# A change to a kernel

A Trainium2 kernel in raw Bass. Each change is traced through the code before it is run; then its result is given, and at the end why.

## The inputs

From the reference program:

~~~python
kernel_name = 'mk_gnn_ffn_d4_gnn_r16_95bd05'
~~~

The reference program's inputs, by name, type and shape:

~~~text
x: float32 [3125, 256]
src: int32 [50000]
dst: int32 [50000]
edge_attr_256: float32 [50000, 256]
L0_gnn_W_lin: float32 [256, 256]
L0_gnn_b_lin: float32 [256]
L0_gnn_W_gat: float32 [256, 256]
L0_gnn_attn_l: float32 [8, 32]
L0_gnn_attn_r: float32 [8, 32]
L0_gnn_gat_bias: float32 [256]
L0_ffn_router_w: float32 [32, 256]
L0_ffn_router_b: float32 [32]
L0_ffn_W1: float32 [32, 256, 64]
L0_ffn_b1: float32 [32, 64]
L0_ffn_W2: float32 [32, 64, 256]
L0_ffn_b2: float32 [32, 256]
L1_gnn_W1: float32 [256, 256]
L1_gnn_b1: float32 [256]
L1_gnn_W2: float32 [256, 256]
L1_gnn_b2: float32 [256]
L1_gnn_W3: float32 [256, 256]
L1_gnn_b3: float32 [256]
L1_gnn_W4: float32 [8, 256]
L1_gnn_b4: float32 [8]
L1_gnn_W5: float32 [8, 256]
L1_gnn_b5: float32 [8]
L1_ffn_Wr: float32 [256, 8]
L1_ffn_br: float32 [8]
L1_ffn_W1: float32 [8, 256, 512]
L1_ffn_b1: float32 [8, 512]
L1_ffn_W2: float32 [8, 512, 256]
L1_ffn_b2: float32 [8, 256]
L1_ffn_gamma: float32 [256]
L1_ffn_beta: float32 [256]
L2_gnn_W1: float32 [4, 256, 512]
L2_gnn_b1: float32 [4, 512]
L2_gnn_bn1_gamma: float32 [4, 512]
L2_gnn_bn1_beta: float32 [4, 512]
L2_gnn_W2: float32 [4, 512, 256]
L2_gnn_b2: float32 [4, 256]
L2_gnn_bn2_gamma: float32 [4, 256]
L2_gnn_bn2_beta: float32 [4, 256]
L2_ffn_Wg: float32 [256, 8]
L2_ffn_bg: float32 [8]
L2_ffn_bias: float32 [8]
L2_ffn_W1: float32 [8, 256, 512]
L2_ffn_b1: float32 [8, 512]
L2_ffn_W2: float32 [8, 512, 256]
L2_ffn_b2: float32 [8, 256]
L3_gnn_W: float32 [256, 256]
L3_gnn_att_src: float32 [8, 32]
L3_gnn_att_dst: float32 [8, 32]
L3_gnn_bias: float32 [256]
L3_gnn_ln_gamma: float32 [256]
L3_gnn_ln_beta: float32 [256]
L3_ffn_attention_mask: float32 [8, 1, 1, 256]
L3_ffn_wr: float32 [256, 1]
L3_ffn_br: float32 [1]
L3_ffn_w1: float32 [256, 1024]
L3_ffn_b1: float32 [1024]
L3_ffn_w2: float32 [1024, 256]
L3_ffn_b2: float32 [256]
~~~

## The kernel

This version passes the check below. Parts that the changes do not touch are left out, as marked.

~~~python
from contextlib import ExitStack, contextmanager
import numpy as np
import concourse.bass as bass
from concourse import mybir
F32 = mybir.dt.float32
I32 = mybir.dt.int32
U32 = mybir.dt.uint32
BF16 = mybir.dt.bfloat16
U16 = mybir.dt.uint16
ALU = mybir.AluOpType
ACT = mybir.ActivationFunctionType
AX = mybir.AxisListType
ENGINE = mybir.EngineType
N, E, D = 3125, 50000, 256
P = 125
T = N // P
EP = 128
CS = -(-E // EP)
# ... lines 19 to 21 left out
QUAD = 4
RING = 64
LOOPS = CS // RING
S = -(-(CS + T - 1) // QUAD) * QUAD
TAIL = S - LOOPS * RING
BANKS = 8
RUNS = 16
RC = -(-CS // RUNS)
C = RUNS * RC
RUN = RC * EP
# ... lines 32 to 37 left out
EH = TH * H
WINDOW = 2 * 128 - H
EDGE_COLS = 512
# ... lines 41 to 46 left out
UNIT = 5
# ... lines 48 to 50 left out
STRIP_COLS = (T + 1) * STRIP
STRIP_SLOTS = 8
# ... lines 53 to 60 stand in the diff
class Tools:
    def __init__(self, steps, loads=()):
        self.steps, self.loads = steps, loads
class Steps:
    def __init__(self, eng, sem):
        self.eng, self.sem, self.n, self.i, self.per = eng, sem, 0, None, 0
# ... lines 67 to 73 left out
    def wait(self, n=None):
# ... lines 75 to 88 left out
class Stage:
    def __init__(self, nc, g, name):
        self.nc, self.g, self.name, self.ctx, self.taken = nc, g, name, ExitStack(), []
# ... lines 92 to 97 left out
    def sb(self, name, shape, dt=F32):
        return self.ctx.enter_context(self.nc.sbuf_tensor(f"{self.name}_{name}", shape, dt))
# ... lines 100 to 105 left out
    def sems(self, name, n):
        return [self.sem(f"{name}{i}") for i in range(n)]
    def gathers(self, n, count, first=0):
        numbers = range(first, first + n)
        got = [self.g.gather_sems[i] for i in numbers], [self.g.gathered[i] for i in numbers]
        for k, i in enumerate(numbers):
            self.g.gathered[i] += 16 * (count[k] if isinstance(count, list) else count)
        return got
    def dram(self, name, shape, dt=F32):
        return self.nc.dram_tensor(f"{self.name}_{name}", shape, dt, kind="Internal").ap()
# ... lines 116 to 186 left out
        first = st.sb("first", [1, CS])
# ... lines 188 to 223 left out
        x_in, small_in, win_in, rows_in = st.sem("x_in"), st.sem("small_in"), st.sem("win_in"), st.gathers(4, 1)[0]
        tabs_out, tabs_in, made = st.sem("tabs_out"), st.sem("tabs_in"), st.sem("made")
        spread_first, summed, dv, steps_known = st.sem("spread_first"), st.sem("summed"), st.sem("dv"), st.sem("steps_known")
# ... lines 227 to 399 left out
def norm_stats(nc, g, name, values=None):
# ... lines 401 to 428 left out
            def _(act):
                act.wait_ge(var_ready, 1)
                act.activation(sd[:], var[:], ACT.Sqrt, bias=eps[:]).then_inc(sd_ready, 1)
def sum_rows(nc, g, name, table, acc):
    with Stage(nc, g, name) as st:
        rows = st.sb("rows", [EP, RING, D])
        hot, part = hots(nc, g, st)
        landed, hot_ready, summed, added = (st.sem(n) for n in ("landed", "hot_ready", "summed", "added"))
        rows_in, before = ring_gathers(st)
        with st.block() as block:
            @block.gpsimd
            def _(pool):
                gather_chunks(pool, g, table, rows, rows_in, summed)
            @block.sync
            def _(sp):
                def quad(s, j):
                    if chunks_in(s, j):
                        wait_for_rows(sp, rows_in, before, s, j)
                        sp.sem_inc(landed, chunks_in(s, j))
                for_quads(sp, quad)
            @block.vector
            def _(v):
                v.sem_inc(added, BANKS)
                for_quads_ahead(v, lambda s, j: make_hot(v, g, hot, s, j, hot_ready),
                                lambda s, j: add_parts(nc, v, g, acc, part, D, s, j, summed, added))
            @block.tensor
            def _(pe):
                multiply_steps(nc, pe, g, hot, part, rows, D, hot_ready, added, landed, summed)
# ... lines 457 to 466 left out
        acc = st0.sb("acc", [P, T, D])
        ring = st0.sb("ring", [128, UNITS_HELD, 3, UNIT * P])
# ... lines 469 to 481 left out
                def _(sp):
                    load_layer(sp, A, 0, w1, w2, cols, w_in)
                    for q in range(UNITS_HELD):
                        load_adjacency(sp, g, adj, ring, 0, 0, q)
                    sp.wait_ge(w_in, 48)
# ... lines 487 to 546 left out
        summed, turn_ready, z_done, z_out = (st.sem(n) for n in ("summed", "turn_ready", "z_done", "z_out"))
# ... lines 548 to 671 left out
        hid_ready, turned, put = (st.sem(n) for n in ("hid_ready", "turned", "put"))
# ... lines 673 to 706 left out
def to_first_edges(pool, g, ready, by, values, done):
    for t in range(T):
# ... lines 709 to 715 stand in the diff
            firsts = st.sb("firsts", [EP, C, H])
            block_in = st.sb("block_in", [EP, 4, RUNS * H])
            tp = [st.ps(f"tp{j}", [128, 512]) for j in range(4)]
            firsts_in, block_ready, turned, put, gated = (st.sem(n) for n in ("firsts_in", "block_ready", "turned", "put", "gated"))
            by_run = firsts[:].rearrange("p (r c) h -> p c r h", r=RUNS)
            with st.block() as block:
# ... lines 722 to 727 stand in the diff
                    for c in range(RC):
# ... lines 729 to 734 stand in the diff
                        pe.wait_ge(block_ready, c + 1)
                        if c >= 4:
                            pe.wait_ge(put, c - 3)
                        pe.transpose(tp[c % 4][:, 0:EP], block_in[:, c % 4, :], g.ident[0:EP, 0:EP]).then_inc(turned, 1)
                @block.vector
                def _(v):
                    v.tensor_scalar(gate[:], g.border[:], -1.0, 1.0, ALU.mult, ALU.add).then_inc(gated, 1)
                    for c in range(RC):
                        v.wait_ge(turned, c + 1)
# ... lines 744 to 751 stand in the diff
        hot = st.sb("hot", [P, AHEAD, 2, BC])
# ... lines 753 to 755 left out
        hot_ready, looked_up, picked, added, put, mixed, extra_in = (
            st.sem(n) for n in ("hot_ready", "looked_up", "picked", "added", "put", "mixed", "extra_in"))
        places_in = st.sems("places_in", LOADS)
        ring.rows_in, ring.before = ring_gathers(st)
        more = st.sb("more", [128, RUN]) if extra is not None else None
        with st.block() as block:
            @block.sync
            def _(sp):
                if extra is not None:
                    sp.dma_start(more[:], extra).then_inc(extra_in, 16)
# ... lines 766 to 772 left out
            def _(pool):
                if extra is not None:
# ... lines 775 to 780 stand in the diff
                    n, j = u // GROUP, u % GROUP
# ... lines 782 to 812 left out
            def _(pe):
# ... lines 814 to 820 left out
                def add_tiles(u):
# ... lines 822 to 825 left out
                    pe.matmul(joined[b % 2][:, 0:BC], g.of_head[0:EH, (RUNS - 1 - r) * H:(RUNS - 1 - r) * H + 128], pick[:, u % AHEAD, :],
                              start=(r == 0), stop=(r == RUNS - 1)).then_inc(added, 1)
                look_up(0)
                for u in range(UNITS_ALL):
# ... lines 830 to 836 stand in the diff
        rows = st.sb("rows", [1, 4, 128])
# ... lines 838 to 842 left out
        first = st.sb("first", [128, RUN]) if out_b is None else None
        ways = [(out_f[:], gate[:, 0:RUN], values[:])]
        ends_at = [out_f[:, RUN - 1:RUN]]
        if out_b is None:
            ends_at = [first[:, RUN - 1:RUN]]
        else:
            ways.append((out_b[:, ::-1], gate[:, RUN:0:-1], values[:, ::-1]))
# ... lines 850 to 855 stand in the diff
                for n, has in enumerate((g.has_border, g.has_border_back)):
                    if op == "max":
                        q.mark(v.tensor_scalar(gates[:, n:n + 1], has[:], -BIG, None, ALU.mult))
# ... lines 859 to 883 left out
            def _(pe):
                pe.wait_ge(ends, 1)
                for n, end in enumerate(ends_at):
                    for m, c in enumerate((end, gates[:, n:n + 1])):
                        pe.transpose(rp[0:1, (2 * n + m) * 128:(2 * n + m + 1) * 128], c, g.ident[:]).then_inc(turned, 1)
# ... lines 889 to 913 stand in the diff
                q.mark(v.scalar_tensor_tensor(logit[:], logit[:], slope, logit[:], ALU.mult, ALU.max))
            q.wait()
        def second(v, q):
# ... lines 917 to 921 left out
        def third(v, q):
            q.then(v.tensor_scalar(gate[:], g.border[:], -1.0, 1.0, ALU.mult, ALU.add))
        def fourth(v, q):
            q.then(v.tensor_tensor(fwd[:], fwd[:], bwd[:], ALU.add))
# ... lines 926 to 944 stand in the diff
                        if m >= 4:
                            pe.wait_ge(put, m - 3)
                        pe.transpose(tp[m % 4][:, 0:128], x[:, c * EP:(c + 1) * EP], g.ident[:]).then_inc(turned, 1)
                @block.vector
                def _(v):
# ... lines 950 to 953 left out
                    if mean is not None:
# ... lines 955 to 967 stand in the diff
            st.sem(n) for n in ("hot_ready", "weight_ready", "msg_ready", "summed", "added"))
        cleared = st.sem("cleared")
        if edge is not None:
            feats_t, result, kept_in = edge
            ef = st.sb("ef", [128, SLOTS, KD, EDGE_COLS])
            own = st.ps("own", [128, 512])
            ef_in = st.sems("ef_in", SLOTS)
            projected, own_put, own_out = st.sem("projected"), st.sem("own_put"), st.sem("own_out")
            ef_v = feats_t.rearrange("(k p) e -> p k e", p=128)
        with st.block() as block:
            @block.scalar
            def _(act):
# ... lines 980 to 984 left out
                for c in range(0, CS, QUAD):
# ... lines 986 to 989 left out
                    if c >= RING:
                        act.wait_ge(summed, c + n - 1 - RING + T)
                    act.activation(rows[:, c % RING:c % RING + n, D:], weight[:, c:c + n, :], ACT.Copy).then_inc(weight_ready, 1)
                if edge is not None:
                    for b in range(put, LOOPS + 1):
# ... lines 995 to 1001 stand in the diff
                def step(s, j):
                    make_hot(v, g, hot, s, j, hot_ready)
# ... lines 1004 to 1010 stand in the diff
# ... lines 1011 to 1016 left out
            def _(pe):
                def project(s, j):
# ... lines 1019 to 1023 left out
                    else:
                        pe.wait_ge(ef_in[slot], s * (16 * QUADS // SLOTS // RING) + 16 * (q // SLOTS + 1))
                        units = [(q, 0, EDGE_COLS)]
                    if q == 0:
                        pe.wait_ge(own_put, LOOPS if isinstance(s, int) else s // RING)
                    for r, lo, n in units:
                        for k in range(KD):
                            mm = pe.matmul(own[:, 0:n], g.edge_proj[:, k, (RUNS - 1 - r) * H:(RUNS - 1 - r) * H + 128], ef[:, slot, k, lo:lo + n],
                                           start=(r == 0 and k == 0), stop=(r == RUNS - 1 and k == KD - 1))
                    mm.then_inc(projected, 1)
# ... lines 1034 to 1051 stand in the diff
                    sp.dma_start(result[:, LOOPS * EDGE_COLS:], kept_in[:, LOOPS * EDGE_COLS:]).then_inc(own_out, 16)
                    sp.wait_ge(own_out, 32)
def attention_in(nc, g, name, lin, w, att, feat, ends, table, el):
    with Stage(nc, g, name) as st:
# ... lines 1056 to 1071 left out
        kept = st.sem("kept")
        (sent,), (before,) = st.gathers(1, T)
# ... lines 1074 to 1091 left out
            def _(pool):
                to_first_edges(pool, g, ends_ready, 2, ends[:, :, H:], sent)
# ... lines 1094 to 1177 left out
def gat(nc, g, A):
    norm_stats(nc, g, "gat_norm")
    with Stage(nc, g, "gat") as st0:
# ... lines 1181 to 1198 stand in the diff
            z = st.sb("z", [P, GRP, D])
# ... lines 1200 to 1202 left out
                def _(sp):
                    sp.dma_start(bias[:], spread(A["L0_gnn_gat_bias"])).then_inc(b_in, 16)
# ... lines 1205 to 1216 left out
def gat_loops(nc, g, A):
    norm_stats(nc, g, "loops_norm")
    with Stage(nc, g, "loops") as st0:
        table = st0.dram("table", (N, D))
        el = st0.sb("el", [P, 2, EH])
        ends = st0.sb("ends", [P, T, 2 * H])
        with Stage(nc, g, "loops_feat") as st:
            feat = st.sb("feat", [P, T, D])
            attention_in(nc, g, "loops_in", None, A["L3_gnn_W"],
                         [a.rearrange("h d -> (h d)") for a in (A["L3_gnn_att_src"], A["L3_gnn_att_dst"])], feat, ends, table, el)
# ... lines 1227 to 1238 stand in the diff
            own, most, edge_scale, own_scale, den = (st.sb(n, [P, T, H]) for n in ("own", "most", "edge_scale", "own_scale", "den"))
# ... lines 1240 to 1242 left out
            with st.block() as block:
                @block.sync
                def _(sp):
                    sp.dma_start(bias[:], spread(A["L3_gnn_bias"])).then_inc(b_in, 16)
                    for t in range(0, T, GRP):
                        sp.dma_start(feat[:, t:t + GRP, :], table.rearrange("(t p) d -> p t d", p=P)[:, t:t + GRP, :]).then_inc(feat_in, 16)
                @block.scalar
                def _(act):
                    act.wait_ge(before_exp, 1)
                    act.activation(edge_scale[:], edge_scale[:], ACT.Exp).then_inc(exps, 1)
                    act.activation(own_scale[:], own_scale[:], ACT.Exp).then_inc(exps, 1)
# ... lines 1254 to 1280 left out
def add_normed(nc, g, name, values, gamma, beta):
    with Stage(nc, g, name) as st:
# ... lines 1283 to 1285 left out
        with st.block() as block:
            @block.sync
            def _(sp):
                sp.dma_start(gb[:, 0, :], spread(gamma)).then_inc(c_in, 16)
                sp.dma_start(gb[:, 1, :], spread(beta)).then_inc(c_in, 16)
            @block.vector
            def _(v):
                q = Steps(v, dv)
                v.wait_ge(c_in, 32)
                with q.loop(T // GRP, GRP + 3) as i:
                    x = g.x[:, at(i, GRP), :]
                    for j in range(GRP):
                        t = i * GRP + j
                        q.mark(v.tensor_scalar(z[:, j, :], values[:, bass.ds(t, 1), 0:D].rearrange("p t d -> p (t d)"), g.mean[:, bass.ds(t, 1)],
                                               g.rstd[:, bass.ds(t, 1)], ALU.subtract, ALU.mult))
                    q.wait()
# ... lines 1302 to 1310 stand in the diff
        own_in = st.sems("own_in", RING // 2 // QUAD)
# ... lines 1312 to 1314 left out
        with st.block() as block:
            @block.scalar
            def _(act):
                for c in range(0, CS, QUAD):
                    n = min(QUAD, CS - c)
                    if c >= RING:
                        act.wait_ge(summed, c + n - 1 - RING + T)
                    act.activation(rows[:, c % RING:c % RING + n, D], mean[:, c:c + n], ACT.Copy).then_inc(msg_ready, 1)
                    for k in range(c, c + n):
                        act.wait_ge(mixed, k + 1)
# ... lines 1325 to 1345 stand in the diff
                        v.tensor_tensor(rows[:, k:k + n, 0:D], rows[:, k:k + n, 0:D], own[:, k % OWN:k % OWN + n, :], ALU.add).then_inc(mixed, n)
# ... lines 1347 to 1351 left out
            def _(pe):
                def quad(s, j):
                    for k, slot in enumerate(load_steps(nc, ENGINE.PE, g.slot_of, s + j, QUAD, RING - 1), j):
# ... lines 1355 to 1361 left out
                        pe.matmul(part[k % BANKS][:, 0:D + 1], hot[:, k % BANKS, :], rows[:, bass.ds(slot, 1), :].rearrange("p a d -> p (a d)"),
                                  start=True, stop=True).then_inc(summed, 1)
                for_quads(pe, quad)
def edge_gat(nc, g, A):
    norm_stats(nc, g, "edge_norm")
    with Stage(nc, g, "edge") as st0:
# ... lines 1368 to 1385 stand in the diff
        w1 = st.sb("w1", [128, KD, D])
# ... lines 1387 to 1393 left out
        rows = st.sb("rows", [P, T, D])
# ... lines 1395 to 1399 left out
        w_in, made, proj_done, proj_ready, dv, normed, x_turned, x_t_ready, kept, e_done, e_out, out = (
            st.sem(n) for n in ("w_in", "made", "proj_done", "proj_ready", "dv", "normed", "x_turned", "x_t_ready", "kept", "e_done", "e_out", "out"))
        (sent,), (before,) = st.gathers(1, T)
# ... lines 1403 to 1419 left out
            def _(pool):
                to_first_edges(pool, g, e_out, 1, ends[:, :, H:], sent)
# ... lines 1422 to 1493 left out
        w_in, normed, turned, x_t_ready, done, taken, own_put, alone_put, bent, x_added, dv = (
            st.sem(n) for n in ("w_in", "normed", "turned", "x_t_ready", "done", "taken", "own_put", "alone_put", "bent", "x_added", "dv"))
# ... lines 1496 to 1498 left out
            def _(sp):
                sp.dma_start(w23[:, :, 0:D], A["L1_gnn_W2_t"].rearrange("(k p) n -> p k n", p=128)).then_inc(w_in, 16)
                sp.dma_start(w23[:, :, D:], A["L1_gnn_W3_t"].rearrange("(k p) n -> p k n", p=128)).then_inc(w_in, 16)
                sp.dma_start(w1[:], A["L1_gnn_W1_t"].rearrange("(k p) n -> p k n", p=128)).then_inc(w_in, 16)
                for n, v in enumerate((A["L1_gnn_b2"], A["L1_gnn_b3"], A["L1_gnn_b1"])):
                    sp.dma_start(b[:, n, :], spread(v)).then_inc(w_in, 16)
# ... lines 1505 to 1578 left out
        w_in, normed, turned, part_ready, kept, done, out = (
            st.sem(n) for n in ("w_in", "normed", "turned", "part_ready", "kept", "done", "out"))
        with st.block() as block:
            @block.sync
            def _(sp):
                if heads is not None:
                    sp.dma_start(w[:], heads).then_inc(w_in, 16)
                    sp.dma_start(b[:], spread(bias)).then_inc(w_in, 16)
# ... lines 1587 to 1639 left out
        hid_done, hid_ready, taken, put, dv = (st.sem(n) for n in ("hid_done", "hid_ready", "taken", "put", "dv"))
# ... lines 1641 to 1700 left out
        w_in, normed, turned, turn_ready, kept, done, out = (
            st.sem(n) for n in ("w_in", "normed", "turned", "turn_ready", "kept", "done", "out"))
# ... lines 1703 to 1764 left out
        dv, waited, gap_ready, exp_ready = (st.sem(n) for n in ("dv", "waited", "gap_ready", "exp_ready"))
# ... lines 1766 to 1799 left out
                def _(act):
                    act.wait_ge(gap_ready, 1)
                    act.activation(share[:, :, 1], share[:, :, 1], ACT.Exp).then_inc(exp_ready, 1)
# ... lines 1803 to 1807 left out
        before = st.sb("before", [P, P])
# ... lines 1809 to 1811 left out
        gate = st.sb("gate", [P, experts, T])
# ... lines 1813 to 1826 left out
        made, ready, counted, dv = (st.sem(n) for n in ("made", "ready", "counted", "dv"))
        with st.block() as block:
            @block.gpsimd
            def _(pool):
                pool.iota(pid[:], pattern=[[0, 1]], base=0, channel_multiplier=1, allow_small_or_imprecise_dtypes=True).then_inc(made, 1)
                pool.iota(starts[:], pattern=[[P, T]], base=0, channel_multiplier=0, allow_small_or_imprecise_dtypes=True).then_inc(made, 1)
                pool.iota(number[:], pattern=[[BODY_TILES, SEAT_BODIES], [1, 4]], base=0, channel_multiplier=0,
                          allow_small_or_imprecise_dtypes=True).then_inc(made, 1)
                pool.memset(ones[:], 1.0).then_inc(made, 1)
# ... lines 1836 to 1899 left out
            rows = st1.sb("rows", [P, T, D])
            logit = st1.sb("logit", [P, T, experts])
# ... lines 1902 to 1912 left out
                    def _(pool):
                        for n in range(top):
                            for t in range(T):
                                pool.indirect_dma_start(out=g.seats, out_offset=bass.IndirectOffsetOnAxis(ap=seat[:, n, t:t + 1], axis=0),
                                                        in_=rows[:, t, :], in_offset=None).then_inc(sent, 16)
                    @block.sync
                    def _(sp):
                        sp.wait_ge(g.weights_in, g.weights_due)
                        sp.wait_ge(sent, before + 16 * top * T)
        expert_tiles(nc, g, f"{name}_ffn", expert_of, w1s, b1s, w2s, b2s, results, experts, hidden, HM, FB)
        seats_back(nc, g, f"{name}_back", seat, share, results, top, relu)
def expert_tiles(nc, g, name, expert_of, w1s, b1s, w2s, b2s, results, experts, hidden, HM, FB):
    BT = BODY_TILES
    with Stage(nc, g, name) as st:
        rows = st.sb("rows", [P, BT, D])
# ... lines 1928 to 1934 left out
        rows_in, y_out = st.sems("rows_in", BT), st.sems("y_out", BT)
# ... lines 1936 to 1943 left out
                def load(s, j):
                    sp.dma_start(rows[:, j:j + 1, :], by_tile[0][:, bass.ds(s + j, 1), :]).then_inc(rows_in[j], 16)
# ... lines 1946 to 2017 left out
def seats_back(nc, g, name, seat, share, results, top, relu):
    PLACES = 8
    with Stage(nc, g, name) as st:
        rows = st.sb("rows", [P, PLACES, D])
        added = st.sem("added")
        order = [(t, n) for t in range(T) for n in range(top)]
        rows_in, before = st.gathers(PLACES, [len(order[j::PLACES]) for j in range(PLACES)])
        with st.block() as block:
            @block.gpsimd
            def _(pool):
                for m, (t, n) in enumerate(order):
                    if m >= PLACES:
                        pool.wait_ge(added, m - PLACES + 1)
                    pool.indirect_dma_start(out=rows[:, m % PLACES, :], out_offset=None, in_=results,
                                            in_offset=bass.IndirectOffsetOnAxis(ap=seat[:, n, t:t + 1], axis=0)).then_inc(rows_in[m % PLACES], 16)
# ... lines 2033 to 2066 left out
            mean = st.sb("mean", [128, KD])
# ... lines 2068 to 2080 left out
            sp_ = st.ps("sp", [128, 512])
# ... lines 2082 to 2103 left out
                def _(act):
                    for n, x in enumerate((p, r, share)):
                        act.wait_ge(exp_in, n + 1)
                        act.activation(x[:], x[:], ACT.Exp).then_inc(exp_out, 1)
# ... lines 2108 to 2194 left out
        weight = st0.sb("weight", [P, T, 1])
        all_w = st0.sb("all_w", [P, N])
        y = st0.sb("y", [P, T, D])
        count = st0.sb("count", [P, 3, T])
        before = st0.sb("before", [P, P])
# ... lines 2200 to 2202 left out
            rows = st.sb("rows", [T, P])
# ... lines 2204 to 2208 left out
                def _(act):
                    act.dma_start(w1s[:], A["L3_ffn_w1"].rearrange("(k p) n -> p k n", p=128)).then_inc(w_in, 16)
                    act.dma_start(w2s[:], A["L3_ffn_w2"].rearrange("(f p) n -> p f n", p=128)).then_inc(w_in, 16)
                    act.dma_start(b1s[:], A["L3_ffn_b1_col"]).then_inc(w_in, 16)
                    act.dma_start(b2s[:], spread(A["L3_ffn_b2"])).then_inc(w_in, 16)
                    act.wait_ge(w_in, 64)
                @block.sync
                def _(sp):
                    sp.wait_ge(rows_ready, 1)
                    sp.dma_start(row_d.rearrange("(t p) -> t p", p=P), rows[:]).then_inc(row_out, 16)
                    sp.wait_ge(row_out, 16)
                    sp.dma_start(all_w[:], spread(row_d)).then_inc(row_in, 16)
                    sp.wait_ge(row_in, 16)
                @block.gpsimd
                def _(pool):
                    pool.iota(pid[:], pattern=[[0, 1]], base=0, channel_multiplier=1, allow_small_or_imprecise_dtypes=True).then_inc(made, 1)
                @block.tensor
                def _(pe):
                    pe.transpose(rp[:, 0:P], weight[:, :, 0], g.ident[0:P, 0:P]).then_inc(turned, 1)
# ... lines 2228 to 2274 left out
def chunks_in(s, j):
    if not isinstance(s, int):
# ... lines 2277 to 2283 stand in the diff
            pool.wait_ge(summed, min(c + QUAD - 1, CS - 1) - RING + T)
        pool.indirect_dma_start(out=rows[:, c % RING, 0:D], out_offset=None, in_=table,
                                in_offset=bass.IndirectOffsetOnAxis(ap=g.src_e[:, c:c + 1], axis=0),
                                ).then_inc(rows_in[c % RING // QUAD], 16)
def wait_for_rows(eng, rows_in, before, s, j):
    sem = j % RING // QUAD
    eng.wait_ge(rows_in[sem], (s + j // RING * RING) * (16 * QUAD // RING) + (before[sem] + 16 * chunks_in(s, j)))
# ... lines 2291 to 2296 left out
def add_parts(nc, v, g, acc, part, width, s, j, summed, added):
    held = len(part)
# ... lines 2299 to 2304 left out
def multiply_steps(nc, pe, g, hot, part, rows, width, hot_ready, added, ready, summed, then=None):
# ... lines 2306 to 2328 left out
def keep_source_ends(v, ready, count, ends, el, kept):
    v.wait_ge(ready, count)
    by_tile = el[:].rearrange("p k (t h) -> p k t h", h=H)
    v.memset(by_tile[:, 1, T // 2:, :], 0.0).then_inc(kept, 1)
    v.tensor_copy(by_tile[:, 0, :, :], ends[:, 0:T:2, 0:H]).then_inc(kept, 1)
    v.tensor_copy(by_tile[:, 1, 0:T // 2, :], ends[:, 1:T:2, 0:H]).then_inc(kept, 1)
    v.wait_ge(kept, 3)
class Ring:
# ... lines 2337 to 2342 stand in the diff
                                in_offset=bass.IndirectOffsetOnAxis(ap=g.src_e[:, c:c + 1], axis=0),
                                ).then_inc(ring.rows_in[c // QUAD], 16)
# ... lines 2345 to 2353 left out
def adjacency_steps(nc, g, A, lo_s, far_s, numbers, strip_of, end_of):
    J = 6
    PS = STRIP_STEPS // J
    with Stage(nc, g, "adj_steps") as st:
        first_i = st.sb("first_i", [1, CS], I32)
        first = st.sb("first", [1, CS])
# ... lines 2360 to 2373 left out
        count = st.sb("count", [EP, STRIP_COLS])
# ... lines 2375 to 2388 left out
        firsts_in, made, first_ready, spread_first, past_ready, summed, end_ready, end_turned = (
            st.sem(n) for n in ("firsts_in", "made", "first_ready", "spread_first", "past_ready", "summed", "end_ready", "end_turned"))
        steps_known, tabs_out, tabs_in, rows_ready, turned, put, dv = (
            st.sem(n) for n in ("steps_known", "tabs_out", "tabs_in", "rows_ready", "turned", "put", "dv"))
# ... lines 2393 to 2465 left out
                def keep(n, j, to):
                    v.wait_ge(turned, n * J + j + 1)
                    v.tensor_copy(to[:].rearrange("p (s j) -> p s j", j=J)[:, :, j], tp[(n * J + j) % 4][:, 0:PS]).then_inc(put, 1)
# ... lines 2469 to 2493 left out
def adjacency_counts(nc, g, adj, lo_s, far_s, numbers, strip_of, end_of):
    SETS, HALF, BODY = 4, STRIP_COLS // 2, 16
    PER_TILE, ACROSS = P // STRIP, STRIP_COLS // STRIP
    with Stage(nc, g, "adj_counts") as st:
# ... lines 2498 to 2504 left out
        put = st.sems("put", 2)
# ... lines 2506 to 2512 left out
        with st.block() as block:
# ... lines 2514 to 2542 left out
            def _(act):
                act.wait_ge(empty, 2)
                nothing = zeros[:].rearrange("p (b c) -> p b c", b=2)
                for w in range(STRIPS):
# ... lines 2547 to 2551 left out
                    held = part[:, w % SETS, :, 0:HALF]
# ... lines 2553 to 2557 left out
            def _(pool):
                for t in range(T):
                    pool.wait_ge(copied, PER_TILE * (t + 1))
                    own = tile[0:P, t % 2, t * P:(t + 1) * P]
                    pool.tensor_tensor(own, own, g.ident[0:P, 0:P], ALU.add).then_inc(mixed, 1)
            @block.sync
            def _(sp):
                for t in range(T):
                    sp.wait_ge(mixed, t + 1)
                    sp.dma_start(adj[t, :, :], tile[:, t % 2, 0:T * P]).then_inc(put[t % 2], 16)
                for n in range(2):
                    sp.wait_ge(put[n], 16 * len(range(n, T, 2)))
# ... lines 2570 to 2577 left out
def build(nc, A, out, layers):
    with ExitStack() as ctx:
# ... lines 2580 to 2586 left out
        def sb(name, shape, dt=F32):
            return ctx.enter_context(nc.sbuf_tensor(name, shape, dt))
# ... lines 2589 to 2592 left out
        g.src_e = sb("src_e", [EP, C], U32)
# ... lines 2594 to 2603 left out
        g.edge_proj = sb("edge_proj", [128, KD, WINDOW])
# ... lines 2605 to 2610 stand in the diff
        prepare(nc, g, A)
# ... lines 2612 to 2617 left out
                def _(sp):
                    out_tiles = out.rearrange("(t p) d -> p t d", p=P)
                    for t in range(0, T, GRP):
                        sp.dma_start(out_tiles[:, t:t + GRP, :], g.x[:, t:t + GRP, :]).then_inc(stored, 16)
                    sp.wait_ge(stored, 16 * (T // GRP))
# ... lines 2623 to 2635 left out
    rows = [np.concatenate(take([f"L2_gnn_{m}1{n}", f"L2_gnn_{m}2{n}"]), 2) for m, n in (("b", ""), ("bn", "_gamma"), ("bn", "_beta"))]
# ... lines 2637 to 2641 left out
    for n, rows in (("L0_ffn_b1", 64), ("L2_ffn_b1", 128), ("L3_ffn_b1", 128)):
# ... lines 2643 to 2652 left out
    A = {n: nc.dram_tensor(n + "_in", v.shape, mybir.dt.from_np(v.dtype), kind="ExternalInput").ap()
         for n, v in arrays.items()}
# ... lines 2655 to 2658 left out
~~~

## The check

Each version is built for the chip and then run in the instruction-level simulator with its race detector on. The run must end, and the outputs must be finite and agree with the reference within bounds. A version can fail by a data race, a semaphore race, a deadlock, NaN or inf, wrong values, a read of memory that it has not written, or a refusal by the build. The simulator fills memory that was never written with NaN and refuses most reads of bytes that still belong to an earlier tile. The race detector takes semaphore waits and drains, with what follows from them, as order. Queue order serves between TensorE's matmuls and transposes, except in the row-tile case below; on another engine it does not order a compute instruction's write after an earlier compute instruction's read, whatever the distance. It also counts as data races, when nothing orders them, two engines on one PSUM bank and 32-partition quadrant, reads included; two matmuls from different row tiles of one tiling mode into one bank and quadrant; and two Pool instructions in which different Q7 cores both read or both write the same 16 partitions, the cores being counted from each operand's start partition. A wait on an engine's compute instruction covers its earlier compute instructions. Most reads of SBUF or PSUM bytes last written under another tensor's name are refused, padding included.

## Change 1, to the kernel above

~~~diff
--- before.py
+++ after.py
@@ -53,8 +53,11 @@
 UNITS_HELD = T // UNIT
 BIG = 1e30
 EPS = 1e-5
+EARLY_AT = {c: m * QUAD for m, c in enumerate(range(RING, CS, 2 * QUAD))}
+EARLY_CHUNKS = [c for q in EARLY_AT for c in range(q, q + QUAD)]
 assert TAIL % QUAD == 0 and RUNS * H == 128 and RC % GRP == 0 and T % GRP == 0
 assert STRIP_STEPS >= CS + STRIPS - 1 and STRIPS <= 128
+assert EARLY_CHUNKS[-1] < CS and RING // QUAD % 2 == 0
 assert CS - LOOPS * RING < TAIL and T + 2 * QUAD < RING
 class Core:
     pass
@@ -709,7 +712,7 @@
         pool.wait_ge(ready, by * (t + 1))
         pool.indirect_dma_start(out=g.first_rows, out_offset=bass.IndirectOffsetOnAxis(ap=g.first_row[:, t:t + 1], axis=0),
                                 in_=values[:, t, :], in_offset=None).then_inc(done, 16)
-def edge_dst(nc, g, name, filled):
+def edge_dst(nc, g, name, filled, ahead):
     with Stage(nc, g, name) as st0:
         gate = st0.sb("gate", [128, RUN + 1])
         with Stage(nc, g, f"{name}_put") as st:
@@ -722,6 +725,9 @@
                 @block.sync
                 def _(sp):
                     sp.dma_start(firsts[:], g.first_rows[0:EPAD, :].rearrange("(p c) h -> p c h", p=EP)).then_inc(firsts_in, 16)
+                @block.gpsimd
+                def _(pool):
+                    ahead.gather(pool, 8)
                 @block.scalar
                 def _(act):
                     act.wait_ge(firsts_in, 16)
@@ -729,6 +735,7 @@
                         if c >= 4:
                             act.wait_ge(turned, c - 3)
                         act.activation(block_in[:, c % 4, :].rearrange("p (r h) -> p r h", h=H), by_run[:, c, :, :], ACT.Copy).then_inc(block_ready, 1)
+                    ahead.keep(act, 8)
                 @block.tensor
                 def _(pe):
                     for c in range(RC):
@@ -744,8 +751,8 @@
                         v.tensor_copy(filled[:, c * EP:(c + 1) * EP], tp[c % 4][:, 0:EP]).then_inc(put, 1)
                     v.wait_ge(gated, 1)
                     v.wait_ge(put, RC)
-        segment_scans(nc, g, f"{name}_fill", filled, gate, "add", filled, None)
-def edge_logits(nc, g, name, el, logit, table, ring, extra=None):
+        segment_scans(nc, g, f"{name}_fill", filled, gate, "add", filled, None, (ahead, 10))
+def edge_logits(nc, g, name, el, logit, table, ring, ahead, extra=None):
     UNITS_ALL, AHEAD, GROUP, LOADS = BLOCKS * RUNS, 3, 4, 3
     with Stage(nc, g, name) as st:
         places = st.sb("places", [P, LOADS, GROUP, 2, BC], BF16)
@@ -775,6 +782,10 @@
                     pool.wait_ge(extra_in, 16)
                     pool.tensor_tensor(logit[:], logit[:], more[:], ALU.add).then_inc(mixed, 1)
                 gather_first(pool, g, table, ring)
+                ahead.gather(pool, 115 if extra is not None else 125)
+            @block.scalar
+            def _(act):
+                ahead.keep(act, 115 if extra is not None else 125)
             @block.vector
             def _(v):
                 def make_hots(u):
@@ -830,7 +841,7 @@
                     if u + 1 < UNITS_ALL:
                         look_up(u + 1)
                     add_tiles(u)
-def segment_scans(nc, g, name, values, gate, op, out_f, out_b):
+def segment_scans(nc, g, name, values, gate, op, out_f, out_b, beside):
     inner, outer, empty = (ALU.add, ALU.max, -BIG) if op == "max" else (ALU.mult, ALU.add, 0.0)
     with Stage(nc, g, name) as st:
         gates = st.sb("gates", [128, 2])
@@ -850,6 +861,14 @@
             ends_at.append(out_b[:, 0:1])
         n_ways = len(ways)
         with st.block() as block:
+            @block.gpsimd
+            def _(pool):
+                ahead, count = beside
+                ahead.gather(pool, count)
+            @block.scalar
+            def _(act):
+                ahead, count = beside
+                ahead.keep(act, count)
             @block.vector
             def _(v):
                 q = Steps(v, dv)
@@ -889,25 +908,29 @@
                 pe.wait_ge(carried, 1)
                 for n in range(n_ways):
                     pe.matmul(cp[:, n:n + 1], carry[0:1, n, :], g.ones[0:1, :], start=True, stop=True).then_inc(spread_out, 1)
-def edge_weights(nc, g, name, logit, weight, slope=None, mean=None, top=False):
+def edge_weights(nc, g, name, logit, weight, ahead, slope=None, mean=None, top=False):
     with Stage(nc, g, name) as st0:
         gate = st0.sb("gate", [128, RUN + 1])
         fwd = st0.sb("fwd", [128, RUN])
         bwd = st0.sb("bwd", [128, RUN])
-        def step(tag, body):
+        def step(tag, body, count):
             with Stage(nc, g, f"{name}_{tag}") as st:
                 dv, before_exp, exps = st.sem("dv"), st.sem("before_exp"), st.sem("exps")
                 with st.block() as block:
+                    @block.gpsimd
+                    def _(pool):
+                        ahead.gather(pool, count)
                     @block.vector
                     def _(v):
                         q = Steps(v, dv)
                         body(v, q)
                         v.sem_inc(before_exp, 1)
-                    if tag == "exp":
-                        @block.scalar
-                        def _(act):
+                    @block.scalar
+                    def _(act):
+                        if tag == "exp":
                             act.wait_ge(before_exp, 1)
                             act.activation(logit[:], logit[:], ACT.Exp).then_inc(exps, 1)
+                        ahead.keep(act, count)
         def first(v, q):
             q.mark(v.tensor_scalar(gate[:], g.border[:], -BIG, None, ALU.mult))
             if slope is not None:
@@ -926,19 +949,25 @@
             q.then(v.tensor_tensor(fwd[:], fwd[:], logit[:], ALU.subtract))
             q.then(v.reciprocal(fwd[:], fwd[:]))
             q.then(v.tensor_tensor(logit[:], logit[:], fwd[:], ALU.mult))
-        step("leaky", first)
-        segment_scans(nc, g, f"{name}_max", logit, gate, "max", fwd, bwd)
-        step("exp", second)
+        step("leaky", first, 3)
+        segment_scans(nc, g, f"{name}_max", logit, gate, "max", fwd, bwd, (ahead, 15))
+        step("exp", second, 6)
         if mean is not None:
-            step("gates", third)
-            segment_scans(nc, g, f"{name}_sum", logit, gate, "add", fwd, bwd)
-            step("divide", fourth)
+            step("gates", third, 1)
+            segment_scans(nc, g, f"{name}_sum", logit, gate, "add", fwd, bwd, (ahead, 15))
+            step("divide", fourth, 12)
         with Stage(nc, g, f"{name}_turn") as st:
             tp = [st.ps(f"tp{j}", [EP, 512]) for j in range(4)]
             turned, put, dv = st.sem("turned"), st.sem("put"), st.sem("dv")
             blocks = [(x, n, c) for c in range(RC) for n, x in enumerate((logit, bwd) if top else (logit,))]
             wv = weight[:].rearrange("p (r c) w -> p c r w", r=RUNS)
             with st.block() as block:
+                @block.gpsimd
+                def _(pool):
+                    ahead.gather(pool, 8)
+                @block.scalar
+                def _(act):
+                    ahead.keep(act, 8)
                 @block.tensor
                 def _(pe):
                     for m, (x, n, c) in enumerate(blocks):
@@ -955,13 +984,14 @@
                         q = Steps(v, dv)
                         q.then(v.tensor_reduce(mean[:], weight[:], AX.X, ALU.add))
                         q.then(v.tensor_scalar(mean[:], mean[:], 1.0 / H, None, ALU.mult))
-def sum_heads(nc, g, name, table, ring, weight, acc, edge=None):
+def sum_heads(nc, g, name, ring, weight, acc, ahead, edge=None):
     WH = weight.shape[2]
     PARTS_HELD = BANKS // 2 if edge is not None else BANKS
     SLOTS, LAST = 4, RUN - LOOPS * EDGE_COLS
     QUADS = RING // QUAD
+    LEAD = 5
     with Stage(nc, g, name) as st:
-        rows, rows_in, before = ring.rows, ring.rows_in, ring.before
+        rows, loaded = ring.rows, st.sems("loaded", RING // QUAD // 2)
         hot = st.sb("hot", [EP, BANKS, P])
         part = [st.ps(f"part{j}", [P, 512]) for j in range(PARTS_HELD)]
         hot_ready, weight_ready, msg_ready, summed, added = (
@@ -995,7 +1025,7 @@
                         keep_own(b)
             @block.gpsimd
             def _(pool):
-                gather_chunks(pool, g, table, rows, rows_in, summed, RING)
+                ahead.gather_rest(pool, ring, summed)
             @block.vector
             def _(v):
                 by_head = "p c (h d) -> p c h d"
@@ -1004,7 +1034,7 @@
                     n = chunks_in(s, j)
                     if n:
                         v.wait_ge(weight_ready, chunks_by(s, j + n - 1) // QUAD if n == QUAD and not isinstance(s, int) else -(-chunks_by(s, j + n - 1) // QUAD))
-                        wait_for_rows(v, rows_in, before, s, j)
+                        ahead.wait_for_rows(v, loaded, ring, s, j)
                     if n:
                         k = j % RING
                         msg = rows[:, k:k + n, 0:D].rearrange(by_head, h=H)
@@ -1034,18 +1064,25 @@
                 if edge is not None:
                     pe.sem_inc(projected, SLOTS)
                 multiply_steps(nc, pe, g, hot, part, rows, D + WH, hot_ready, added, msg_ready, summed, project if edge is not None else None)
-            if edge is not None:
-                @block.sync
-                def _(sp):
-                    with sp.Fori(0, LOOPS) as i:
-                        for q in range(QUADS):
-                            sp.wait_ge(projected, i * QUADS + q + 1)
-                            sp.dma_start(ef[:, q % SLOTS, :, :], ef_v[:, :, bass.ds(i * EDGE_COLS + q * RUN, EDGE_COLS)]).then_inc(ef_in[q % SLOTS], 16)
-                    for q in range(RUNS // 2):
-                        sp.wait_ge(projected, LOOPS * QUADS + q + 1)
+            @block.sync
+            def _(sp):
+                def load_feats(n):
+                    q = n % QUADS
+                    sp.wait_ge(projected, n + 1)
+                    if n < LOOPS * QUADS:
+                        sp.dma_start(ef[:, n % SLOTS, :, :], ef_v[:, :, n // QUADS * EDGE_COLS + q * RUN:][:, :, 0:EDGE_COLS]).then_inc(ef_in[n % SLOTS], 16)
+                    else:
                         for a in range(2):
                             lo = (2 * q + a) * RUN + LOOPS * EDGE_COLS
-                            sp.dma_start(ef[:, q % SLOTS, :, a * LAST:(a + 1) * LAST], ef_v[:, :, lo:lo + LAST]).then_inc(ef_in[q % SLOTS], 16)
+                            sp.dma_start(ef[:, n % SLOTS, :, a * LAST:(a + 1) * LAST], ef_v[:, :, lo:lo + LAST]).then_inc(ef_in[n % SLOTS], 16)
+                ahead.all_kept(sp)
+                ahead.ready(sp, loaded, ring)
+                for n in range(LOOPS * QUADS + RUNS // 2):
+                    if edge is not None:
+                        load_feats(n)
+                    c = (n + LEAD) * QUAD
+                    ahead.load(sp, ring, c, summed, loaded)
+                if edge is not None:
                     sp.wait_ge(own_put, LOOPS)
                     sp.dma_start(result[:, 0:LOOPS * EDGE_COLS], kept_in[:, 0:LOOPS * EDGE_COLS]).then_inc(own_out, 16)
                     sp.wait_ge(own_put, LOOPS + 1)
@@ -1181,18 +1218,19 @@
         table = st0.dram("table", (N, D))
         logit = st0.sb("logit", [128, RUN])
         el = st0.sb("el", [P, 2, EH])
+        ahead = Ahead(g, st0, "gat", table)
         with Stage(nc, g, "gat_feat") as st:
             feat = st.sb("feat", [P, T, D])
             ends = st.sb("ends", [P, T, 2 * H])
             attention_in(nc, g, "gat_in", (A["L0_gnn_W_lin"], A["L0_gnn_b_lin"]), A["L0_gnn_W_gat"],
                          [a.rearrange("h d -> (h d)") for a in (A["L0_gnn_attn_l"], A["L0_gnn_attn_r"])], feat, ends, table, el)
-            edge_dst(nc, g, "gat_dst", logit)
+            edge_dst(nc, g, "gat_dst", logit, ahead)
         ring = Ring(nc, g, st0, "ring", D + H)
-        edge_logits(nc, g, "gat_logits", el, logit, table, ring)
+        edge_logits(nc, g, "gat_logits", el, logit, table, ring, ahead)
         weight = st0.sb("weight", [EP, C, H])
-        edge_weights(nc, g, "gat_weights", logit, weight, slope=0.2)
+        edge_weights(nc, g, "gat_weights", logit, weight, ahead, slope=0.2)
         acc = st0.sb("acc", [P, T, D + H])
-        sum_heads(nc, g, "gat_sum", table, ring, weight, acc, (A["edge_attr_t"], g.edge_own, logit))
+        sum_heads(nc, g, "gat_sum", ring, weight, acc, ahead, (A["edge_attr_t"], g.edge_own, logit))
         with Stage(nc, g, "gat_out") as st:
             bias = st.sb("bias", [P, D])
             share = st.sb("share", [P, T, H])
@@ -1227,12 +1265,13 @@
         ring = Ring(nc, g, st0, "ring", D + 2 * H)
         weight = st0.sb("weight", [EP, C, 2 * H])
         with Stage(nc, g, "loops_soft") as st:
+            ahead = Ahead(g, st, "loops", table)
             logit = st.sb("logit", [128, RUN])
-            edge_dst(nc, g, "loops_dst", logit)
-            edge_logits(nc, g, "loops_logits", el, logit, table, ring)
-            edge_weights(nc, g, "loops_weights", logit, weight, slope=0.2, top=True)
+            edge_dst(nc, g, "loops_dst", logit, ahead)
+            edge_logits(nc, g, "loops_logits", el, logit, table, ring, ahead)
+            edge_weights(nc, g, "loops_weights", logit, weight, ahead, slope=0.2, top=True)
         acc = st0.sb("acc", [P, T, D + 2 * H])
-        sum_heads(nc, g, "loops_sum", table, ring, weight, acc)
+        sum_heads(nc, g, "loops_sum", ring, weight, acc, ahead)
         with Stage(nc, g, "loops_join") as st:
             feat = st.sb("feat", [P, T, D])
             feat_in = st.sem("feat_in")
@@ -1302,9 +1341,9 @@
                     q.then(v.tensor_tensor(z[:], z[:], over_tiles(gb[:, 0, :]), ALU.mult))
                     q.then(v.tensor_tensor(z[:], z[:], over_tiles(gb[:, 1, :]), ALU.add))
                     q.then(v.tensor_tensor(x, x, z[:], ALU.add))
-def sum_edges(nc, g, name, table, ring, feats, mean, acc):
+def sum_edges(nc, g, name, ring, feats, mean, acc, ahead):
     with Stage(nc, g, name) as st:
-        rows, rows_in, before = ring.rows, ring.rows_in, ring.before
+        rows, loaded = ring.rows, st.sems("loaded", RING // QUAD // 2)
         own = st.sb("own", [EP, RING // 2, D])
         hot, part = hots(nc, g, st)
         hot_ready, mixed, msg_ready, summed, added = (st.sem(n) for n in ("hot_ready", "mixed", "msg_ready", "summed", "added"))
@@ -1325,21 +1364,24 @@
                         act.activation(rows[:, k % RING, 0:D], rows[:, k % RING, 0:D], ACT.Copy, scale=mean[:, k:k + 1]).then_inc(msg_ready, 1)
             @block.gpsimd
             def _(pool):
-                gather_chunks(pool, g, table, rows, rows_in, summed, RING)
+                ahead.gather_rest(pool, ring, summed)
             @block.sync
             def _(sp):
+                ahead.all_kept(sp)
+                ahead.ready(sp, loaded, ring)
                 for c in range(0, CS, QUAD):
                     n = min(QUAD, CS - c)
                     if c >= OWN:
                         sp.wait_ge(mixed, c + n - OWN)
                     sp.dma_start(own[:, c % OWN:c % OWN + n, :], feats_v[:, c:c + n, :]).then_inc(own_in[c % OWN // QUAD], 16)
+                    ahead.load(sp, ring, c + 2 * QUAD, summed, loaded)
             @block.vector
             def _(v):
                 def step(s, j):
                     make_hot(v, g, hot, s, j, hot_ready)
                     n = chunks_in(s, j)
                     if n:
-                        wait_for_rows(v, rows_in, before, s, j)
+                        ahead.wait_for_rows(v, loaded, ring, s, j)
                         v.wait_ge(own_in[j % OWN // QUAD], s * 16 // OWN + (16 * (j // OWN) + 16))
                     if n:
                         k = j % RING
@@ -1368,18 +1410,19 @@
         table = st0.dram("table", (N, D))
         mean = st0.sb("mean", [EP, C])
         ring = Ring(nc, g, st0, "ring", D + 1)
+        ahead = Ahead(g, st0, "edge", table)
         with Stage(nc, g, "edge_soft") as st1:
             proj = st1.sb("proj", [128, KD, 2 * H])
             ends = st1.sb("ends", [P, T, 2 * H])
             el = st1.sb("el", [P, 2, EH])
             logit = st1.sb("logit", [128, RUN])
             edge_in(nc, g, A, proj, ends, table, el)
-            edge_dst(nc, g, "edge_dst", logit)
-            edge_logits(nc, g, "edge_logits", el, logit, table, ring, g.edge_own)
+            edge_dst(nc, g, "edge_dst", logit, ahead)
+            edge_logits(nc, g, "edge_logits", el, logit, table, ring, ahead, g.edge_own)
             weight = st1.sb("weight", [EP, C, H])
-            edge_weights(nc, g, "edge_weights", logit, weight, mean=mean)
+            edge_weights(nc, g, "edge_weights", logit, weight, ahead, mean=mean)
         acc = st0.sb("acc", [P, T, D + 1])
-        sum_edges(nc, g, "edge_sum", table, ring, A["edge_attr_256"], mean, acc)
+        sum_edges(nc, g, "edge_sum", ring, A["edge_attr_256"], mean, acc, ahead)
         edge_out(nc, g, A, acc)
 def edge_in(nc, g, A, proj, ends, table, el):
     with Stage(nc, g, "edge_in") as st:
@@ -2277,7 +2320,7 @@
         return QUAD
     return max(0, min(QUAD, CS - (s + j)))
 def ring_gathers(st):
-    return st.gathers(RING // QUAD, [sum(min(QUAD, CS - c) for c in range(n * QUAD, CS, RING)) for n in range(RING // QUAD)])
+    return st.gathers(RING // QUAD, [sum(min(QUAD, CS - c) for c in range(n * QUAD, CS, RING) if c not in EARLY_AT) for n in range(RING // QUAD)])
 def gather_chunks(pool, g, table, rows, rows_in, summed, first=0):
     for c in range(first, CS):
         if c >= RING and c % QUAD == 0:
@@ -2337,6 +2380,57 @@
     def __init__(self, nc, g, st, name, width):
         self.rows = st.sb(f"{name}_rows", [EP, RING, width])
         self.rows_in = self.before = None
+class Ahead:
+    HELD, FIRST, CHUNKS = 8, EARLY_AT, EARLY_CHUNKS
+    def __init__(self, g, st, name, table):
+        self.g, self.table, self.taken, self.put = g, table, 0, 0
+        self.held = st.sb(f"{name}_held", [EP, self.HELD, D])
+        counts = [len(self.CHUNKS[k::self.HELD]) for k in range(self.HELD)]
+        self.arrived, self.arrived_before = st.gathers(self.HELD, counts, 16)
+        self.kept, self.kept_before = st.gathers(self.HELD, counts, 16 + self.HELD)
+    def gather(self, pool, count):
+        for m in range(self.taken, min(self.taken + count, len(self.CHUNKS))):
+            k = m % self.HELD
+            if m >= self.HELD:
+                pool.wait_ge(self.kept[k], self.kept_before[k] + 16 * (m // self.HELD))
+            c = self.CHUNKS[m]
+            pool.indirect_dma_start(out=self.held[:, k, :], out_offset=None, in_=self.table,
+                                    in_offset=bass.IndirectOffsetOnAxis(ap=self.g.src_e[:, c:c + 1], axis=0),
+                                    ).then_inc(self.arrived[k], 16)
+            self.taken += 1
+    def keep(self, act, count):
+        for m in range(self.put, min(self.put + count, len(self.CHUNKS))):
+            k = m % self.HELD
+            act.wait_ge(self.arrived[k], self.arrived_before[k] + 16 * (m // self.HELD + 1))
+            act.dma_start(self.g.pre[m, :, :], self.held[:, k, :]).then_inc(self.kept[k], 16)
+            self.put += 1
+    def all_kept(self, eng):
+        assert self.taken == self.put == len(self.CHUNKS), (self.taken, self.put, len(self.CHUNKS))
+        for k in range(self.HELD):
+            eng.wait_ge(self.kept[k], self.kept_before[k] + 16 * len(self.CHUNKS[k::self.HELD]))
+    def ready(self, eng, loaded, ring):
+        for k in range(0, RING // QUAD, 2):
+            eng.wait_ge(ring.rows_in[k], ring.before[k] + 16 * QUAD)
+            eng.sem_inc(loaded[k // 2], 16)
+    def load(self, eng, ring, c, summed, loaded):
+        if c in self.FIRST:
+            eng.wait_ge(summed, c + QUAD - 1 - RING + T)
+            m, k = self.FIRST[c], c % RING
+            eng.dma_start(ring.rows[:, k:k + QUAD, 0:D], self.g.pre[m:m + QUAD, :, :].rearrange("c p d -> p c d")).then_inc(loaded[k // (2 * QUAD)], 16)
+    def wait_for_rows(self, eng, loaded, ring, s, j):
+        k = j % RING // QUAD
+        if k % 2 == 0:
+            eng.wait_ge(loaded[k // 2], s // RING * 16 + 16 * (1 + j // RING) if isinstance(s, int) else s * 16 // RING + 16)
+        else:
+            wait_for_rows(eng, ring.rows_in, ring.before, s, j)
+    def gather_rest(self, pool, ring, summed):
+        for q in range(RING, CS, QUAD):
+            if q not in self.FIRST:
+                pool.wait_ge(summed, min(q + QUAD - 1, CS - 1) - RING + T)
+                for c in range(q, min(q + QUAD, CS)):
+                    pool.indirect_dma_start(out=ring.rows[:, c % RING, 0:D], out_offset=None, in_=self.table,
+                                            in_offset=bass.IndirectOffsetOnAxis(ap=self.g.src_e[:, c:c + 1], axis=0),
+                                            ).then_inc(ring.rows_in[c % RING // QUAD], 16)
 def gather_first(pool, g, table, ring):
     for c in range(RING):
         pool.indirect_dma_start(out=ring.rows[:, c, 0:D], out_offset=None, in_=table,
@@ -2605,6 +2699,7 @@
         g.lookup = nc.dram_tensor("lookup", (BLOCKS * RUNS, 2, BC), BF16, kind="Internal").ap()
         g.edge_own = nc.dram_tensor("edge_own", (128, RUN), F32, kind="Internal").ap()
         g.first_rows = nc.dram_tensor("first_rows", (EPAD + N, H), F32, kind="Internal").ap()
+        g.pre = nc.dram_tensor("pre", (len(EARLY_CHUNKS), EP, D), F32, kind="Internal").ap()
         g.seats = nc.dram_tensor("seats", (SEATS, D), F32, kind="Internal").ap()
         g.mean = sb("mean", [P, T])
         g.rstd = sb("rstd", [P, T])
~~~

### Trace

1. Hunks in roughly the diff's order.
- Constants: `EARLY_AT`, `EARLY_CHUNKS`, an assert.
- `edge_dst`, `edge_logits`, `segment_scans`, `edge_weights`: Pool calls `ahead.gather`, Activation calls `ahead.keep`, with counts.
- `sum_heads`: `loaded` semaphores; Pool runs `gather_rest`; SP unrolls the feature loads and adds `all_kept`, `ready`, `load`.
- `gat`, `gat_loops`, `edge_gat`: an `Ahead` each. In `gat_loops` it belongs to the inner stage `loops_soft`.
- `sum_edges`: the same replacement as in `sum_heads`.
- `ring_gathers`: leaves the early quads out of the counts.
- `Ahead`: SBUF `held` (8 slots), gather semaphores 16–23 and 24–31.
- `build`: DRAM `g.pre`.

2. Constants. CS = ceil(50000/128) = 391, T = 25, LOOPS = 6, S = 416, TAIL = 32, H = 8. `range(64, 391, 8)` gives 64, 72, ..., 384, which is 41 quads and 164 chunks. The last chunk is 387, below 391. All these quads have an even ring quad number. `ring_gathers` then counts 4 gathers for each even number, which matches `gather_first` plus nothing from `gather_rest`. Closed by `if q not in self.FIRST`.

3. Do the counts reach 164? For gat and loops: 8+10+125 = 143, +3 = 146, +15 = 161, and `exp` takes the last 3. For edge: 18+115 = 133, then 136, 151, 157, 158, and 164 in the sum scans. `min(..., len(self.CHUNKS))` caps the rest, so the assert in `all_kept` holds.

4. The `held` slots. Chunk m=8 goes to slot 0 and waits `kept[0] >= before + 16`, set by the store of m=0. m=163 goes to slot 3 and waits 16*20, the store of m=155. `keep` waits `arrived` at 16*(m//8+1). Each semaphore has one DMA in flight, so the full count is unambiguous. Gather and keep counts are equal in each block, so Pool and Activation do not block each other for ever. The stores of m=156..163 are awaited by no gather; only `all_kept`, on SP inside the sum stage, waits for them.

5. Semaphores 16 to 31: does `g.gather_sems` have 32 entries? Its length is in left-out lines of `build`; it cannot be decided here.

6. `g.pre`: written by Activation's DMAs, read by SP's loads. SP runs `all_kept` before any `load`, so the DRAM read follows the full counts. The next layer's stores come after the vector has consumed the last load. Operands are plain fp32 copies on SP and Activation, legal there.

7. SP progress in `sum_heads`. n=11 loads c=64 and waits `summed >= 64+3-64+25 = 28`. `load_feats(11)` already waited `projected >= 12`, which is SLOTS=4 plus 8 projections, around step 28. PE has feature quads up to 11 and needs quad 12 only near step 48, so no cycle forms. A middle trip, n=51, c=224, waits 188, while features up to step 204 are present. The last early quad, c=384, comes at n=91. Features continue to n=103. In `sum_edges`, c=56 loads 64 and c=376 loads 384; the `own` ring stays ahead likewise. No deadlock is found.

8. Does `loaded` count correctly? `ready` adds 16 after the first gathers, and each later round adds 16. For the tail, s=384, j=0: 6*16 + 16 = 112 = seven increments. In the loop, s=64, j=0: 32, which is right. What of j=64 with a register s? The register branch is `s * 16 // RING + 16` and has no `j // RING` term, while the int branch has one and the older `wait_for_rows` has `j // RING * RING` for both. If `for_quads_ahead` calls `step(s, 64)` inside the loop, the wait for chunk 64 is only 16. That is met by `ready` before the load, so the vector's multiply on slots 0–3 would race SP's DMA. The body of `for_quads_ahead` is left out; the suspicion stays open, as possible.

9. Lifetime of `held`. In `gat` and `edge_gat` it lies in `st0`, which lives past `all_kept`. In `gat_loops` the line is `ahead = Ahead(g, st, "loops", table)` with `st` = `loops_soft`. It is the first buffer of that stage, just after `weight`. The stage ends after `edge_weights`, and then `acc = st0.sb("acc", [P, T, D + 2 * H])` is allocated: 25*272*4 = 27200 bytes. `held` was 8*256*4 = 8192 bytes. With stage memory released and reused, `acc` falls on `held`.

10. Who orders the last reads of `held` before the first write of `acc`? The stores of chunks 156–163 are issued by Activation by the end of the `exp` step. Nothing there waits for `kept`; the turn block adds zero instructions for this layer. Engine progress or a block end does not show that these stores completed: the Trainium skill's DMA page gives the completion semaphore as the ordering an author has. The only wait is `all_kept` on SP, concurrent with the other engines of `sum_heads`.

11. Does something protect the writes? The adds into `acc` follow matmuls, these follow the vector's messages, and those follow `loaded[0]`, which SP raises only after `all_kept`. So the accumulating writes are ordered. An initial clear is not: `sum_heads` makes `cleared = st.sem("cleared")`, and a sum into a fresh `acc` needs a clear before its first read. The clear's line is left out. Its printed neighbours show no wait on `kept`, and the diff adds none on vector or scalar ahead of `wait_for_rows`. A clear at the start of the block writes tiles 0–7 of `acc` while stores from `held` count as still reading there.

12. Remaining places. Ring slots rewritten by SP wait for the same `summed` value as Pool's gathers did. `rows[..., D:]` by Activation is disjoint from 0:D. `sum_rows` still uses all-Pool gathers with the reduced counts, but no printed call reaches it.

13. Weighing. The counts, slots, DRAM hand-over and SP progress close. Two places do not: the freed `held` under `acc` in `gat_loops`, whose last eight stores only SP awaits, and the missing `j // RING` for a register s. Both would show as unordered accesses to SBUF. The second would be met earlier, in `gat`, if the lookahead crosses the loop edge. The deciding lines of both are partly left out, so some chance of a pass remains. The forecast is a data race.

Verdict before the run: it fails with a data race (chance of passing: 36 in 100).

### Result

The version failed with a data race.

~~~text
RaceCondition: Single-core race (core 0)
WRITE(loops_acc) without proper synchronization with prior op READ(loops_soft_loops_held) that updates gathered24 to 1008, but this WRITE only waited on gathered24 >= 992. The prior op is SDMA packets on HWDGE queue of Activation (qActDynamicHW) engines 0,1,2,3,4,5,6,7,8,9,10,11,12,13,14,15 (#488 on engine 0).
Prior Instruction I-35616 : ACT DMACopy wait:S[gathered16]>=1008 out=[dt.float32@pre_set+5242880:[[256, 128], [1, 256]]] in=[dt.float32@loops_soft_loops_held_set:[[2048, 128], [1, 256]]] queue=qActDynamicHW mode=Copy oob_is_err=True cce_op=AluOpType.bypass single_packet=False ant_dge_precooked=True  update:S[gathered24]+=16
Current Instruction I-36699 : DVE Memset out=[dt.float32@loops_acc_set:[[6800, 125], [1, 6800]]] mode=Const constant=0  update:S[loops_sum_cleared]++1
~~~

## Trying a fix

Steps 9 to 11 found this fault. `loops_acc` took the bytes of `loops_soft_loops_held`, and the DVE Memset I-36699 ran with only `gathered24` >= 992 behind it. The read by I-35616 completes at 1008. The repair must await the last stores before `loops_soft` ends.

~~~diff
--- before.py
+++ after.py
@@ -969,4 +969,5 @@
                 def _(act):
                     ahead.keep(act, 8)
+                    ahead.all_kept(act)
                 @block.tensor
                 def _(pe):
~~~

Activation now waits for the full counts of all eight `kept` semaphores in the turn block, before `held` can be released. The earlier value 992 came from a Pool wait in an earlier block, so such waits likely reach DVE through block ends. All 164 chunks are put by then in each layer, so the assert holds and no space is added. The remaining risk is a fault in `loops_sum` itself, though the same code already ran in `gat`. Chance of passing: 84 in 100.

The patched version failed with a data race.

~~~text
RaceCondition: Single-core race (core 0)
READ(loops_ring_rows) without proper synchronization with prior op WRITE(loops_ring_rows) that updates loops_sum_loaded0 to 32, but this READ only waited on loops_sum_loaded0 >= 16 since its last clear or decrement (3314 increments before that are not counted). The prior op is SDMA packets on HWDGE queue of SP (qSPDynamicHW) engines 0,1,2,3,4,5,6,7,8,9,10,11,12,13,14,15 (#970 on engine 0).
Prior Instruction I-39587 :  SP DMACopy wait:S[loops_sum_summed]>=28 out=[dt.float32@loops_ring_rows_set:[[17408, 128], [272, 4], [1, 256]]] in=[dt.float32@pre_set:[[256, 128], [32768, 4], [1, 256]]] queue=qSPDynamicHW mode=Copy oob_is_err=True cce_op=AluOpType.bypass single_packet=False ant_dge_precooked=True  update:S[loops_sum_loaded0]+=16
[cut]
~~~

### A second try, on top of the first

The run shows that the first fault is gone and that another one, which it hid, now shows. Step 8 had suspected it. I-39587 is SP's `load` for c=64: its wait is `summed` >= 28 = 64+3-64+25, and it fills ring slots 0 to 3. `ready` leaves `loaded[0]` at 16 and this load raises it to 32, yet the reader waited only for 16. The message is cut before the reader; only the vector waits on `loaded`. Likely `step(s, 64)` runs inside the loop with a register s, where the added `s * 16 // RING + 16` in `wait_for_rows` omits the ring round in j. In `gat` and `edge`, waits for later DMAs of SP likely hid the slip; `loops` has no such DMA. The register branch must add 16 for each whole ring in j, as the other branch does.

~~~diff
--- before.py
+++ after.py
@@ -2422,5 +2422,5 @@
         k = j % RING // QUAD
         if k % 2 == 0:
-            eng.wait_ge(loaded[k // 2], s // RING * 16 + 16 * (1 + j // RING) if isinstance(s, int) else s * 16 // RING + 16)
+            eng.wait_ge(loaded[k // 2], s // RING * 16 + 16 * (1 + j // RING) if isinstance(s, int) else s * 16 // RING + 16 * (1 + j // RING))
         else:
             wait_for_rows(eng, ring.rows_in, ring.before, s, j)
~~~

For j = 64 the wait becomes 32 in the first trip and 112 in the sixth, which the load of c=384 supplies. SP issues each of these loads once `summed` lies 36 short of its chunk, so the vector's longer wait should close no cycle. For j below 64 nothing changes. A register lookahead past j = 64 would be new trouble, but the odd quads' old wait would likely have hung there already. Code after `loops_sum` has not yet run with this change. Chance of passing: 85 in 100.

The patched version passed the check.

The run confirms both repairs together; the patched version was not run on a chip. Two faults are cured: `ahead.all_kept(act)` awaits the stores before `loops_soft` closes, and the vector now waits for the load of its own ring round. What is given up is the overlap of the last stores with the next stage. A wait by the vector ahead of the clear of `acc` would have served as well, so the first try was too strict in asking for the wait before `loops_soft` ends. The body of `for_quads_ahead` is not printed, but the second patch changes only waits with a register s and a j of `RING` or more, so the pass after it shows that the lookahead goes there. In `edge` the printed `own_in` wait for chunk 64 is for a DMA that SP issues after the load of that chunk. That SP's later DMAs also hid the slip in `gat` rests partly on left-out lines.

## Why change 1 failed

Two rules decide the case. The first is about reuse of memory, the second about reuse of a semaphore. Bytes that a DMA reads may be written under a new name by a compute instruction only when that write is ordered behind that DMA's completion, for which the Trainium skill's DMA page gives the full semaphore count. A wait that reuses one semaphore in each ring round must name the round that it reads, for a register s as for an int, unless another wait already orders the read after that round's load.

Before the change neither could go wrong here. There was no `held` under `acc`, and the older `wait_for_rows` carries the round in `j // RING * RING` for both kinds of s. Its replacement lost that term in the register branch only, so a wait across the loop edge was met by the round before.

A chip has nothing holding the memset back either, so zeros could reach `pre`; the long gap makes that improbable (not run).

The trace in hindsight. The forecast of a data race was right, and both of its suspicions came true. Steps 9 to 11 decided the first message: freed `held`, eight unawaited stores, a clear of `acc` ahead of any wait for those stores' `kept` counts. "Nothing there waits for `kept`" in step 10 holds only for these last stores: Pool's gathers of m = 161 to 163 in the `exp` step do wait for earlier ones. Step 11 inferred the clear from `cleared`, its line being left out; the message confirms it as one Memset over all 6800 elements. Step 5's doubt is settled: `st.gathers` takes entries 24 to 31 of `g.gather_sems` for `kept` while the kernel is built, and the build went through.

Step 8 named the second fault, though it rested on the left-out `for_quads_ahead`. Step 13 expected it to be met earlier, in `gat`; the check reported it in `loops_sum`, and only once the first fault was mended. The patched version has the `j // RING` term in both branches.

To carry over. When a change adds DMAs that read a staging buffer in an inner stage, check that the first write that reuses its bytes is ordered behind the completion of every slot's last DMA, for instance by a wait for its full count. A wait before the stage closes does this; a wait by one engine inside the next stage does not, unless the engine that writes is ordered after it. When it rewrites a ring wait, check that every branch counts the ring round, for a lookahead across the loop edge too, or that another wait covers the load.
